# A change to a kernel

A Trainium2 kernel in raw Bass. Each change is traced through the code before it is run; then its result is given, and at the end why.

## The inputs

From the reference program:

~~~python
kernel_name = 'mk_sandwich_d1_jaxref_r2_2f6a4d'
~~~

The reference program's inputs, by name, type and shape:

~~~text
L0_attn_x: float32 [8, 1024, 512]
L0_attn_A: float32 [128, 128]
L0_attn_B_w: float32 [128, 512]
L0_attn_B_b: float32 [128]
L0_attn_C_w: float32 [512, 128]
L0_attn_C_b: float32 [512]
L0_attn_D_w: float32 [512, 512]
L0_attn_D_b: float32 [512]
L0_attn_s_w1: float32 [256, 512]
L0_attn_s_b1: float32 [256]
L0_attn_s_w2: float32 [128, 256]
L0_attn_s_b2: float32 [128]
L0_attn_g_w: float32 [512, 512]
L0_attn_g_b: float32 [512]
L0_ffn_Ws1: float32 [512, 256]
L0_ffn_Ws2: float32 [256, 512]
L0_ffn_W1: float32 [8, 512, 256]
L0_ffn_W2: float32 [8, 256, 512]
L0_ffn_Wr: float32 [512, 8]
~~~

## The kernel

This version passes the check below. Parts that the changes do not touch are left out, as marked.

~~~python
from contextlib import ExitStack
import concourse.bass as bass
from concourse import mybir
ALU = mybir.AluOpType
ACT = mybir.ActivationFunctionType
AX = mybir.AxisListType
F32 = mybir.dt.float32
F32R = mybir.dt.float32r
# ... lines 9 to 14 stand in the diff
    NE, _, FH = W1.shape
    KD = D // P
    KF = FH // P
    L = T // P
    MS = 4
    NM = L // MS
    assert NS == P and D == 512 and FH == 256 and L == 8 and T == P * L
    x_v = x.rearrange("b (c j) d -> b c j d", j=L)
    out_v = out.rearrange("b (c j) d -> b c j d", j=L)
    x1_dram = nc.dram_tensor("x1_scratch", [NB, T, D], F32).ap()
    x1_v = x1_dram.rearrange("b (c j) d -> b c j d", j=L)
    with ExitStack() as ctx:
        def sb(name, shape, dt=F32):
            return ctx.enter_context(nc.sbuf_tensor(name, shape, dt))
        def sem(name):
            return ctx.enter_context(nc.semaphore(name))
        def pair(name, cols):
            return sb(name + "_hi", [P, cols], F32R), sb(name + "_lo", [P, cols], F32R)
        s1_w = pair("s1w", KD * FH)
        s2_w = pair("s2w", KF * NS)
        b_w = pair("bw", KD * NS)
        c_w = pair("cw", D)
# ... lines 37 to 45 stand in the diff
        xin = sb("xin", [P, L, D])
        xres = sb("xres", [P, L, D])
        work = sb("work", [P, L, D])
        xT_hi = sb("xT_hi", [P, L, KD, P], F32R)
        xT_lo = sb("xT_lo", [P, L, KD, P], F32R)
        x2T_hi = sb("x2T_hi", [P, MS, KD, P], F32R)
        x2T_lo = sb("x2T_lo", [P, MS, KD, P], F32R)
        h1_hi = sb("h1_hi", [P, KF, MS * P], F32R)
        h1_lo = sb("h1_lo", [P, KF, MS * P], F32R)
        h2_hi = sb("h2_hi", [P, KF, MS * P], F32R)
        h2_lo = sb("h2_lo", [P, KF, MS * P], F32R)
# ... lines 57 to 60 left out
        hs_hi = sb("hs_hi", [P, 2, P], F32R)
        hs_lo = sb("hs_lo", [P, 2, P], F32R)
# ... lines 63 to 69 stand in the diff
        st6 = sb("st6", [P, 4, 6])
        mv1 = sb("mv1", [P, L, 2])
# ... lines 72 to 75 left out
        mvx = sb("mvx", [P, L, 2])
        rsx = sb("rsx", [P, L])
# ... lines 78 to 96 stand in the diff
                    ft_hi=L, sig_ok=NM * KF, s_ok=NM,
# ... lines 98 to 104 stand in the diff
        lo_pool = sem("weights_lo_pool")
        pw_mm = sem("pw_mm")
# ... lines 107 to 116 stand in the diff
            "pr", "h", "hr", "hr1", "y", "acc")}
        def body_at(name, b, i=0):
            k = BODY[name]
            return b * k + (k if k == 16 else i + 1)
# ... lines 121 to 128 left out
        raw = {"s1": work_f[:, 0:KD * FH], "b": work_f[:, KD * FH:KD * (FH + NS)],
               "s2": u[:, MS:MS + KF, :].rearrange("p a b -> p (a b)"),
# ... lines 131 to 151 stand in the diff
        at = {k: apt[:, i, :] for i, k in enumerate(POW)}
        idx = {k: i for i, k in enumerate(POW)}
# ... lines 154 to 165 left out
        LAST_BANKS = dict(zip(range(MS, L), (TM[2], TM[0], *TR)))
        def z_bank(rep, j):
            return LAST_BANKS[j] if rep == NB else tm_bank(f"z{j}")
        def ft_bank(rep, j):
# ... lines 170 to 181 stand in the diff
        def slot(ring, name):
            size, order = ring
# ... lines 184 to 197 left out
        def fm_bank(name):
            return FM[slot(FM_RING, name)]
        def tr_bank(name):
            return TR[slot(TR_RING, name)]
        def hf_row(name):
            return hf[:, slot(HF_RING, name), :]
        def wait_free(eng, ring, name, b, rep, freed):
            prev, back = before(ring, name, rep)
            if prev is None:
                return
            batch_of = b + (back + shift(prev))
            item = int(prev[1]) if len(prev) == 2 else KF * int(prev[1]) + int(prev[2])
            sem_name = freed[prev[0]]
# ... lines 211 to 219 stand in the diff
        q_h = [work[:, 5, i * FH:(i + 1) * FH].rearrange("p (f n) -> p f n", n=P) for i in range(2)]
        q_small = work[:, 6, :]
        q_mv, q_rs, q_d = q_small[:, 0:2], q_small[:, 2:3], q_small[:, 3:4]
        q_lg, q_mx, q_pr = q_small[:, 8:16], q_small[:, 16:24], q_small[:, 24:24 + NE]
        q_wr = xres[:, 0, 0:KD * NE].rearrange("p (k n) -> p k n", n=NE)
# ... lines 225 to 227 left out
        q_w2 = [rows(xin, 2).rearrange("p (k n) -> p k n", n=D), rows(xin, 6).rearrange("p (k n) -> p k n", n=D)]
        q_s1 = rows(xres, 2).rearrange("p (k n) -> p k n", n=FH)
        q_s2 = rows(xres, 4).rearrange("p (k n) -> p k n", n=D)
        x1_t = x1_dram.rearrange("b t d -> (b t) d")
        out_t = out.rearrange("b t d -> (b t) d")
        def take(eng, name, n=1):
            eng.wait_ge(EDGE[name], n)
            eng.sem_inc(EDGE[name], -n)
        def if_routed(eng):
            eng.wait_ge(flag_ok, 1)
# ... lines 238 to 240 left out
        def _(eng):
            def load(name, src, n):
                eng.dma_start(raw[name] if name in ("c", "r") else kt(raw[name], n), src).then_inc(w_ld[name], 16)
# ... lines 244 to 249 left out
            eng.dma_start(PA, A).then_inc(w_ld["a"], 16)
            eng.dma_start(at[1], AT).then_inc(w_ld["a"], 16)
            eng.dma_start(ident[:, :], eye).then_inc(w_ld["a"], 16)
            load("s1", tiles(s1T), FH)
            eng.wait_ge(lo_pool, LO_POOL["constants"])
            for row, src, dst in BIAS_ROWS:
                eng.dma_start(dst[row:row + 1, :], src[None, :]).then_inc(w_ld["bias"], 16)
            load_x(0, 1)
            load("b", tiles(BwT), NS)
            load("s2", tiles(s2T), NS)
            with nc.allow_non_contiguous_dma(reason="bias columns"):
                eng.dma_start(b_col[:, 0:2], s1b.rearrange("(k p) -> p k", p=P)).then_inc(w_ld["small"], 16)
                eng.dma_start(b_col[:, 2:3], s2b.rearrange("(k p) -> p k", p=P)).then_inc(w_ld["small"], 16)
                eng.dma_start(b_col[:, 3:4], Bb.rearrange("(k p) -> p k", p=P)).then_inc(w_ld["small"], 16)
            load("g", tiles(gwT), D)
            load("d", tiles(DwT), D)
            load("c", CwT, D)
# ... lines 267 to 274 stand in the diff
                    for m in range(NM):
                        load_x(b + 1, m)
                if rep == 0:
                    eng.wait_ge(lo_pool, LO_POOL["d"])
                for m in range(NM):
                    js = slice(m * MS, (m + 1) * MS)
                    if rep > 0:
                        if m == NM - 1:
# ... lines 283 to 285 left out
                        if m < NM - 1:
# ... lines 287 to 311 left out
            with if_routed(eng):
# ... lines 313 to 316 left out
                with eng.Fori(0, NT) as t:
                    eng.dma_start(q_x1, x1_t[bass.ts(t, P), :]).then_inc(EDGE["x_in"], 16)
# ... lines 319 to 326 left out
                    eng.dma_start(out_t[bass.ts(t, P), :], q_o).then_inc(EDGE["o_st"], 16)
                    take(eng, "o_st", 16)
        @block.tensor
        def _(eng):
# ... lines 331 to 334 left out
            def power(i):
                if i == 0:
                    eng.wait_ge(w_ld["a"], 3 * 16)
# ... lines 338 to 340 left out
                eng.matmul(SC[:, 0:P], lhsT, rhs, start=True, stop=True).then_inc(pw_mm, 1)
            def scan_step(b, rep, i):
                if i == 0:
                    eng.wait_ge(S["u_ok"], prep_at("u_ok", b, NM - 1))
                else:
                    eng.wait_ge(S["scan_ok"], body_at("scan_ok", b, i - 1))
# ... lines 347 to 360 left out
                m.then_inc(S["scan_done"], 1)
            def G(b, rep, j, steps={}):
# ... lines 363 to 365 left out
                for k in range(KD):
                    m = mm3(ps, (xT_hi[:, j, k, :], xT_lo[:, j, k, :]),
                            [w[:, k * D:(k + 1) * D] for w in g_w], False, k == KD - 1)
                    if k == KD - 1:
                        m.then_inc(S["g_done"], 1)
                    if k in steps:
                        scan_step(b, rep, steps[k])
            def Y(b, rep, j):
# ... lines 374 to 379 left out
                eng.wait_ge(S["hs_hi_ok"], body_at("hs_hi_ok", b, j))
                eng.wait_ge(S["hs_lo_ok"], body_at("hs_lo_ok", b, j))
                mm3(ps, (hs_hi[:, j % 2, :], hs_lo[:, j % 2, :]), [w[:, :] for w in c_w], False, True)\
                    .then_inc(S["y_done"], 1)
# ... lines 384 to 387 left out
            def T(b, rep, j):
                wait_free(eng, TR_RING, f"t{j}", b, rep, TR_FREED)
                eng.wait_ge(S["xn2_ok"], body_at("xn2_ok", b, j))
                transposes(tr_bank(f"t{j}"), work[:, j, :]).then_inc(S["t_done"], 1)
# ... lines 392 to 398 left out
            def W1f(b, rep, m, f):
                name = f"w{m}{f}"
                i = b + shift(name)
                if f == 0:
                    eng.wait_ge(S["t_hi"], body_at("t_hi", i, m * MS + MS - 1))
                    eng.wait_ge(S["t_lo"], body_at("t_lo", i, m * MS + MS - 1))
                wait_free(eng, FM_RING, name, b, rep, FM_FREED)
                for k in range(KD):
                    o = k * FH + f * P
# ... lines 408 to 428 stand in the diff
                if s == 0:
                    eng.wait_ge(S["h2hi_ok"], body_at("h2hi_ok", i, KF * m + KF - 1))
                    eng.wait_ge(S["h2lo_ok"], body_at("h2lo_ok", i, KF * m + KF - 1))
                if rep < NB or j < MS + 2:
                    wait_free(eng, TM_RING, f"z{j}", b, rep, TM_FREED)
                else:
                    eng.wait_ge(S["t_lo"], body_at("t_lo", i, L - 1))
# ... lines 436 to 442 stand in the diff
                if f == 0:
                    eng.wait_ge(S["ft_hi"], prep_at("ft_hi", b + 1, m * MS + MS - 1))
                    eng.wait_ge(S["ft_lo"], prep_at("ft_lo", b + 1, m * MS + MS - 1))
                wait_free(eng, FM_RING, name, b, rep, FM_FREED)
                js = slice(m * MS, (m + 1) * MS)
                for k in range(KD):
                    o = k * FH + f * P
                    r = mm3(fm_bank(name)[:, :], [w[:, o:o + P] for w in s1_w],
                            (xT_hi[:, js, k, :], xT_lo[:, js, k, :]), k == 0, k == KD - 1)
                r.then_inc(S["h_done"], 1)
            def B(b, rep, m):
                js = slice(m * MS, (m + 1) * MS)
                wait_free(eng, FM_RING, f"b{m}", b, rep, FM_FREED)
# ... lines 456 to 459 left out
            def SG(b, rep, m):
                wait_free(eng, FM_RING, f"s{m}", b, rep, FM_FREED)
                ps = fm_bank(f"s{m}")[:, :]
                for f in range(KF):
                    hi, lo = [w[:, f * NS:(f + 1) * NS] for w in s2_w]
                    eng.wait_ge(S["h1hi_ok"], prep_at("h1hi_ok", b + 1, KF * m + f))
                    eng.matmul(ps, hi, h1_hi[:, f, :], start=(f == 0), stop=False)
                    eng.matmul(ps, lo, h1_hi[:, f, :], start=False, stop=False)
                    eng.wait_ge(S["h1lo_ok"], prep_at("h1lo_ok", b + 1, KF * m + f))
                    r = eng.matmul(ps, hi, h1_lo[:, f, :], start=False, stop=(f == KF - 1))
                r.then_inc(S["s_done"], 1)
            def tail_and_scan(b, rep):
# ... lines 472 to 479 left out
                W1f(*a, 1, 0)
                scan_step(*a, 2)
# ... lines 482 to 488 stand in the diff
                W2(*a, 5)
# ... lines 490 to 496 stand in the diff
            def body(b, rep):
                a = (b, rep)
# ... lines 499 to 533 left out
                if prep:
                    FT(*a, 6)
# ... lines 536 to 544 stand in the diff
                    W2(*a, 2)
                    H(*a, 1, 0)
# ... lines 547 to 550 left out
                    B(*a, 1)
# ... lines 552 to 561 stand in the diff
                    W2(*a, 2)
                    T(*a, 7)
                    W2(*a, 3)
            def parts_of(name, lo, lo_at):
                eng.wait_ge(hi_ok, HI[name])
# ... lines 567 to 609 left out
            eng.wait_ge(hi_ok, HI["g"])
# ... lines 611 to 629 stand in the diff
                for f in range(KF):
                    for k in range(KD):
                        r = eng.matmul(TM[0][:, f * P:(f + 1) * P], w1[:, k, f * P:(f + 1) * P], q_xT[:, k, :],
                                       start=(k == 0), stop=(k == KD - 1))
                r.then_inc(EDGE["h"], 1)
                take(eng, "hr")
                for f in range(KF):
                    r = eng.matmul(TM[1][:, :], q_h[1][:, f, :], w2[:, f, :], start=(f == 0), stop=(f == KF - 1))
                r.then_inc(EDGE["y"], 1)
                take(eng, "acc")
            with if_routed(eng):
                take(eng, "ws_in", 48)
                with eng.Fori(0, NT) as t:
# ... lines 643 to 647 left out
                    r.then_inc(EDGE["lg"], 1)
# ... lines 649 to 656 left out
        def _(eng):
            def high_part(name):
                load = "bias" if name in ("by", "bg") else name
                eng.wait_ge(w_ld[load], 16 * (len(BIAS_ROWS) if load == "bias" else 1))
                eng.activation(PARTS[name][0], raw[name], ACT.Copy).then_inc(hi_ok, 1)
            def copy_power(i):
                eng.wait_ge(pw_mm, i + 1)
                eng.activation(POWERS[i][0], SC[:, 0:P], ACT.Copy).then_inc(pw_cp, 1)
            def gate(b, rep, j):
                eng.wait_ge(S["g_done"], body_at("g_done", b, j))
# ... lines 667 to 669 left out
                elif rep == 0 and j in (0, 2, 3, 4):
                    eng.wait_ge(*{0: (lo_pool, LO_POOL["s1"]), 2: (lo_dve, LO_DVE["b"]), 3: (lo_pool, LO_POOL["c"]),
                                  4: (lo_pool, LO_POOL["f2"])}[j])
                eng.activation(work[:, j, :], tm_bank(f"g{j}")[:, :], ACT.Sigmoid).then_inc(S["gate_ok"], 1)
            def hs(b, rep, j):
                if j < L - 1:
                    eng.wait_ge(S["scan_ok"], body_at("scan_ok", b, 5 + j))
                if j >= 2:
                    eng.wait_ge(S["y_done"], body_at("y_done", b, j - 2))
                src = u[:, j, :] if j < L - 1 else carry[:, 1:P + 1]
                eng.activation(hs_hi[:, j % 2, :], src, ACT.Copy).then_inc(S["hs_hi_ok"], 1)
# ... lines 681 to 689 stand in the diff
                eng.wait_ge(S["ft_done"], prep_at("ft_done", b + 1, j))
                if rep >= 0:
                    eng.wait_ge(S["y_done"], body_at("y_done", b, j))
                eng.activation(xT_hi[:, j, :, :], ft_bank(rep, j)[:, :].rearrange("p (k n) -> p k n", n=P), ACT.Copy)\
                   .then_inc(S["ft_hi"], 1)
            def hidden(b, rep, m, f):
                name = f"w{m}{f}"
                i = b + shift(name)
                eng.wait_ge(S["w1_done"], body_at("w1_done", i, KF * m + f))
                wait_free(eng, HF_RING, name, b, rep, HF_FREED)
# ... lines 700 to 710 stand in the diff
                wait_free(eng, HF_RING, name, b, rep, HF_FREED)
                eng.activation(hf_row(name), fm_bank(name)[:, :], ACT.Sigmoid, bias=b_col[:, f:f + 1])\
                   .then_inc(S["sig_ok"], 1)
            def s_gate(b, rep, m):
                eng.wait_ge(S["s_done"], prep_at("s_done", b + 1, m))
                if m or rep >= 0:
                    eng.wait_ge(S["u_ok"], prep_at("u_ok", b + 1 if m else b, (m - 1) % NM))
                eng.activation(sg[:, :], fm_bank(f"s{m}")[:, :], ACT.Sigmoid, bias=b_col[:, 2:3])\
                   .then_inc(S["s_ok"], 1)
            def zn(b, rep, j):
                eng.wait_ge(S["z_nm"], body_at("z_nm", b + shift(f"z{j}"), j))
                eng.activation(work[:, j, :], z_bank(rep, j)[:, :], ACT.Identity, bias=nmz[:, j:j + 1],
                               scale=rsz[:, j:j + 1]).then_inc(S["zn_ok"], 1)
            def tail_and_scan(b, rep):
                a = (b, rep)
                tail = rep > 0
                gate(*a, 0)
                if tail:
                    hidden(*a, 1, 0)
# ... lines 730 to 736 stand in the diff
                    zn(*a, 5)
                hs(*a, 0)
                hs(*a, 1)
                if tail:
                    zn(*a, 6)
                gate(*a, 3)
                if tail:
                    zn(*a, 7)
            def body(b, rep):
# ... lines 746 to 767 left out
                t_hi(*a, 2)
# ... lines 769 to 771 left out
                t_hi(*a, 3)
# ... lines 773 to 778 left out
                    ft_hi(*a, 6)
# ... lines 780 to 786 stand in the diff
                    zn(*a, 1)
                    sig(*a, 1, 0)
                    t_hi(*a, 6)
# ... lines 790 to 792 left out
                    t_hi(*a, 7)
# ... lines 794 to 800 stand in the diff
                    zn(*a, 0)
                    t_hi(*a, 7)
                    zn(*a, 1)
                    zn(*a, 2)
            eng.wait_ge(lo_pool, LO_POOL["constants"])
# ... lines 806 to 809 left out
            high_part("s1")
# ... lines 811 to 820 left out
            eng.wait_ge(w_ld["small"], 3 * 16)
# ... lines 822 to 841 left out
            high_part("c")
            high_part("f1")
            sig(*a, 1, 1)
            copy_power(21)
            high_part("f2")
# ... lines 847 to 853 stand in the diff
                tail_and_scan(b, 1)
                body(b, 1)
            tail_and_scan(NB - 1, NB - 1)
            body(NB - 1, NB - 1)
# ... lines 858 to 867 stand in the diff
                take(eng, "h")
# ... lines 869 to 872 left out
            with if_routed(eng):
                with eng.Fori(0, NT) as t:
                    take(eng, "tr")
                    eng.activation(q_xT, TR[0][:, :].rearrange("p (k n) -> p k n", n=P), ACT.Copy).then_inc(EDGE["xt"], 1)
                    take(eng, "d")
                    eng.activation(q_d, q_d, ACT.Exp).then_inc(EDGE["e"], 1)
# ... lines 879 to 882 left out
        def _(eng):
            def link(ins):
                ins.then_inc(chain, 1)
                eng.wait_ge(chain, 1)
                eng.sem_inc(chain, -1)
# ... lines 888 to 890 left out
            def ln1_stats(n, j):
# ... lines 892 to 894 left out
                if j % MS == MS - 1:
                    m = j // MS
                    js = slice(m * MS, (m + 1) * MS)
                    eng.tensor_scalar(ve1[:, js], mv1[:, js, 1], EPS, None, ALU.add).then_inc(S["l1_var"], 1)
            def ln1_norm(n, j):
                eng.wait_ge(S["l1_rs"], prep_at("l1_rs", n, j // MS))
                eng.tensor_scalar(xin[:, j, :], xin[:, j, :], mv1[:, j, 0:1], rs1[:, j:j + 1],
                                  ALU.subtract, ALU.mult).then_inc(S["xn_ok"], 1)
            def scan_add(b, rep, i):
                eng.wait_ge(S["scan_done"], body_at("scan_done", b, i))
                if i == 0:
                    if rep > 0:
                        eng.wait_ge(S["hs_hi_ok"], body_at("hs_hi_ok", b - 1, L - 1))
# ... lines 908 to 914 left out
                r.then_inc(S["scan_ok"], 1)
            def hs_low(b, rep, j):
                eng.wait_ge(S["hs_hi_ok"], body_at("hs_hi_ok", b, j))
# ... lines 918 to 920 left out
            def attn(b, rep, j):
                eng.wait_ge(S["y_done"], body_at("y_done", b, j))
                eng.wait_ge(S["gate_ok"], body_at("gate_ok", b, j))
# ... lines 924 to 927 left out
                eng.tensor_scalar(rsv[:, j:j + 1], mvv[:, j, 1:2], EPS, None, ALU.add).then_inc(S["v_var"], 1)
            def attn_norm(b, rep, j):
                eng.wait_ge(S["v_rs"], body_at("v_rs", b, j))
                eng.tensor_scalar(work[:, j, :], work[:, j, :], mvv[:, j, 0:1], rsv[:, j:j + 1],
                                  ALU.subtract, ALU.mult).then_inc(S["vn_ok"], 1)
            def x1_stats(b, rep, j):
                eng.wait_ge(S["x1_ok"], body_at("x1_ok", b, j))
                stats(xres[:, j, :], 2, mvx[:, j, :])
                eng.tensor_scalar(rsx[:, j:j + 1], mvx[:, j, 1:2], EPS, None, ALU.add).then_inc(S["x1_var"], 1)
            def x1_norm(b, rep, j):
                eng.wait_ge(S["x1_rs"], body_at("x1_rs", b, j))
                eng.tensor_scalar(work[:, j, :], xres[:, j, :], mvx[:, j, 0:1], rsx[:, j:j + 1],
                                  ALU.subtract, ALU.mult).then_inc(S["xn2_ok"], 1)
# ... lines 941 to 943 left out
            def t_low(b, rep, j):
                eng.wait_ge(S["t_hi"], body_at("t_hi", b, j))
                low_of(x2T_lo[:, j % MS, :, :], tr_bank(f"t{j}"), x2T_hi[:, j % MS, :, :]).then_inc(S["t_lo"], 1)
# ... lines 947 to 949 left out
            def h1(b, rep, m, f):
# ... lines 951 to 953 left out
                eng.scalar_tensor_tensor(out=h, in0=fm_bank(name)[:, :], scalar=b_col[:, f:f + 1], in1=h,
                                         op0=ALU.add, op1=ALU.mult).then_inc(S["h1_ok"], 1)
                eng.wait_ge(S["h1_ok"], prep_at("h1_ok", b + 1, i))
                if m or rep >= 0:
                    eng.wait_ge(S["s_done"], prep_at("s_done", b + 1 if m else b, (m - 1) % NM))
                eng.tensor_copy(h1_hi[:, f, :], h).then_inc(S["h1hi_ok"], 1)
            def u_of(b, rep, m):
                eng.wait_ge(S["s_ok"], prep_at("s_ok", b + 1, m))
                eng.wait_ge(S["b_done"], prep_at("b_done", b + 1, m))
                if rep >= 0:
                    eng.wait_ge(S["hs_hi_ok"], body_at("hs_hi_ok", b, min(m * MS + MS - 1, L - 2)))
                js = slice(m * MS, (m + 1) * MS)
                eng.scalar_tensor_tensor(out=u[:, js, :].rearrange("p a b -> p (a b)"), in0=fm_bank(f"b{m}")[:, :],
                                         scalar=b_col[:, 3:4], in1=sg[:, :], op0=ALU.add, op1=ALU.mult)\
                   .then_inc(S["u_ok"], 1)
            def h2(b, rep, m, f):
                name = f"w{m}{f}"
                i = b + shift(name)
                eng.wait_ge(S["sq_ok"], body_at("sq_ok", i, KF * m + f))
                if m:
                    eng.wait_ge(S["w2_done"], body_at("w2_done", i, m * MS - 1))
# ... lines 975 to 989 stand in the diff
                stats(z_bank(rep, j)[:, :], 3, mvz[:, j, :])
                eng.tensor_scalar(rsz[:, j:j + 1], mvz[:, j, 1:2], EPS, None, ALU.add).then_inc(S["z_var"], 1)
            def z_shift(b, rep, j):
                i = b + shift(f"z{j}")
                eng.wait_ge(S["z_rs"], body_at("z_rs", i, j))
                eng.scalar_tensor_tensor(out=nmz[:, j:j + 1], in0=mvz[:, j, 0:1], scalar=-1.0, in1=rsz[:, j:j + 1],
                                         op0=ALU.mult, op1=ALU.mult).then_inc(S["z_nm"], 1)
            def tail_and_scan(b, rep):
                a = (b, rep)
                tail, prep = rep > 0, rep + 1 < NB
# ... lines 1000 to 1033 left out
                if tail:
# ... lines 1035 to 1039 left out
                if tail:
# ... lines 1041 to 1043 left out
                    ln1_stats(b + 1, 6)
                if tail:
# ... lines 1046 to 1053 stand in the diff
            def body(b, rep):
                a = (b, rep)
# ... lines 1056 to 1125 left out
                if prep:
# ... lines 1127 to 1129 left out
                    z_stats(*a, 1)
                    z_shift(*a, 0)
# ... lines 1132 to 1138 stand in the diff
                    z_shift(*a, 2)
                    z_stats(*a, 3)
# ... lines 1141 to 1144 left out
                else:
# ... lines 1146 to 1150 left out
                    t_low(*a, 6)
                    z_shift(*a, 0)
# ... lines 1153 to 1164 stand in the diff
                ln1_stats(0, j)
# ... lines 1166 to 1176 left out
            low_part(eng, "s2").then_inc(lo_dve, 1)
            eng.wait_ge(w_ld["small"], 3 * 16)
# ... lines 1179 to 1184 left out
            eng.wait_ge(hi_ok, HI["bg"])
            for row, _, raw_row in BIAS_ROWS:
                if row % 64:
                    dst = (bias_y if raw_row is brow else bias_g)[row:row + 1, :]
                    r = eng.tensor_tensor(dst, raw_row[row:row + 1, :], dst.bitcast(F32), ALU.subtract)
# ... lines 1190 to 1194 left out
            h1(*a, 1, 0)
            h1(*a, 1, 1)
# ... lines 1197 to 1232 stand in the diff
                eng.tensor_scalar(q_rs, q_mv[:, 1:2], EPS, None, ALU.add).then_inc(EDGE["var"], 1)
                take(eng, "rs")
                return eng.tensor_scalar(dst, src, q_mv[:, 0:1], q_rs, ALU.subtract, ALU.mult)
            with if_routed(eng):
                with eng.Fori(0, NT) as t:
                    take(eng, "x_in", 16)
                    routed_norm(q_xn, q_x1).then_inc(EDGE["xn"], 1)
                    take(eng, "lg")
                    link(eng.tensor_copy(q_lg, SC[:, 0:NE]))
                    link(eng.max(q_mx, q_lg))
                    eng.tensor_tensor(q_d, q_mx[:, 1:2], q_mx[:, 0:1], ALU.subtract).then_inc(EDGE["d"], 1)
# ... lines 1244 to 1248 left out
                    eng.memset(flag[:, 2:3], 0.0).then_inc(EDGE["pr"], 1)
# ... lines 1250 to 1258 left out
                    eng.tensor_tensor(q_o, q_xn, q_x1, ALU.add).then_inc(EDGE["o_ok"], 1)
        @block.gpsimd
        def _(eng):
            eng.memset(brow, 0.0)
            eng.memset(grow, 0.0)
            eng.memset(negh[:, :], -0.5).then_inc(lo_pool, 1)
            eng.wait_ge(lo_pool, LO_POOL["constants"])
# ... lines 1266 to 1277 left out
            def z_rs(b, j):
                eng.wait_ge(S["z_var"], body_at("z_var", b, j))
                power(rsz[:, j:j + 1], rsz[:, j:j + 1], 1).then_inc(S["z_rs"], 1)
            def x1(b, j):
# ... lines 1282 to 1285 left out
                eng.tensor_tensor(xres[:, j, :], work[:, j, :], xres[:, j, :], ALU.add).then_inc(S["x1_ok"], 1)
            def outs(b, j):
                eng.wait_ge(S["zn_ok"], body_at("zn_ok", b, j))
                eng.tensor_tensor(work[:, j, :], work[:, j, :], xres[:, j, :], ALU.add).then_inc(S["out_ok"], 1)
            def h1_low(n, m, f):
                name, i = f"h{m}{f}", KF * m + f
                eng.wait_ge(S["h1hi_ok"], prep_at("h1hi_ok", n, i))
                eng.tensor_tensor(h1_lo[:, f, :], hf_row(name), h1_hi[:, f, :].bitcast(F32),
                                  ALU.subtract).then_inc(S["h1lo_ok"], 1)
            def h2_low(b, m, f):
                name, i = f"w{m}{f}", KF * m + f
                eng.wait_ge(S["h2hi_ok"], body_at("h2hi_ok", b, i))
                eng.tensor_tensor(h2_lo[:, f, :], hf_row(name), h2_hi[:, f, :].bitcast(F32),
                                  ALU.subtract).then_inc(S["h2lo_ok"], 1)
            def tail(b, ln1):
# ... lines 1301 to 1347 left out
            low_part(eng, "s1").then_inc(lo_pool, 1)
            ln1_rs(0, 1)
            h1_low(0, 0, 0)
            h1_low(0, 0, 1)
# ... lines 1352 to 1358 stand in the diff
            body(0, 0)
            with eng.Fori(1, NB - 1) as b:
                tail(b - 1, b + 1)
                body(b, 1)
# ... lines 1363 to 1370 stand in the diff
                    power(q_rs, q_rs, 1).then_inc(EDGE["rs"], 1)
def kernel(**inputs):
# ... lines 1373 to 1394 left out
~~~

## The check

Each version is built for the chip and then run in the instruction-level simulator with its race detector on. The run must end, and the outputs must be finite and agree with the reference within bounds. A version can fail by a data race, a semaphore race, a deadlock, NaN or inf, wrong values, a read of memory that it has not written, or a refusal by the build. The simulator fills memory that was never written with NaN and refuses most reads of bytes that still belong to an earlier tile.

## Change 1, to the kernel above

~~~diff
--- before.py
+++ after.py
@@ -9,6 +9,7 @@
 I32 = mybir.dt.int32
 P = 128
 EPS = 1e-5
+ROUTE_GAP = 16.5
 def build(nc, x, A, AT, BwT, Bb, CwT, Cb, DwT, Db, s1T, s1b, s2T, s2b, gwT, gb, Ws1, Ws2, W1, W2, Wr, eye, out):
     NB, T, D = x.shape
     NS = A.shape[0]
@@ -37,9 +38,7 @@
         d_w = pair("dw", KD * D)
         g_w = pair("gw", KD * D)
         f1_w = pair("f1w", KD * FH)
-        RC = 2 * NE
-        f2_hi = sb("f2w_hi", [P, KD * RC + KF * D], F32R)
-        f2_lo = sb("f2w_lo", [P, KF * D], F32R)
+        f2_w = pair("f2w", KF * D)
         ones2 = sb("ones2", [P, P], F32R)
         bias_y = sb("bias_y", [P, D], F32R)
         bias_g = sb("bias_g", [P, D], F32R)
@@ -63,7 +62,6 @@
         POW = [1, 2, 3, 4, 5, 6, 7, 8, 16, 24, 32, 64, 96, 128, 256, 384, 512]
         apt = sb("apt", [P, len(POW), P])
         ident = sb("ident", [P, P])
-        comb = sb("comb", [RC, NE])
         b_col = sb("b_col", [P, 4])
         negh = sb("negh", [P, MS])
         first_sigmoid = sb("first_sigmoid", [P, 1])
@@ -78,19 +76,19 @@
         mvz = sb("mvz", [P, L, 2])
         rsz = sb("rsz", [P, L])
         nmz = sb("nmz", [P, L])
-        lgt = sb("lgt", [P, MS * NE])
-        mx8 = sb("mx8", [P, MS, 8])
-        dif = sb("dif", [P, NB * L])
+        wr = sb("wr", [P, KD, NE])
+        wr_gap = sb("wr_gap", [P, KD, NE, NE])
+        gap_max = sb("gap_max", [P, 1])
         flag = sb("flag", [P, 4])
         flag_i = sb("flag_i", [P, 1], I32)
         TR = [ctx.enter_context(nc.psum_tensor(f"TR{i}", [P, 512], F32)) for i in range(2)]
         TM = [ctx.enter_context(nc.psum_tensor(f"TM{i}", [P, 512], F32)) for i in range(3)]
         FM = [ctx.enter_context(nc.psum_tensor(f"FM{i}", [P, 512], F32)) for i in range(2)]
         SC = ctx.enter_context(nc.psum_tensor("SC", [P, 512], F32))
-        BODY = dict(g_done=L, scan_done=12, y_done=L, t_done=L, w1_done=NM * KF, r_done=NM, rt_done=NM, w2_done=L,
-                    gate_ok=L, hs_hi_ok=L, t_hi=L, relu_ok=NM * KF, sq_ok=NM * KF, lg_ok=NM, zn_ok=L,
+        BODY = dict(g_done=L, scan_done=12, y_done=L, t_done=L, w1_done=NM * KF, w2_done=L,
+                    gate_ok=L, hs_hi_ok=L, t_hi=L, relu_ok=NM * KF, sq_ok=NM * KF, zn_ok=L,
                     scan_ok=12, hs_lo_ok=L, v_ok=L, v_var=L, vn_ok=L, x1_var=L, xn2_ok=L, t_lo=L, h2hi_ok=NM * KF,
-                    z_var=L, z_nm=L, top_ok=NM,
+                    z_var=L, z_nm=L,
                     v_rs=L, x1_ok=L, x1_rs=L, h2lo_ok=NM * KF, z_rs=L, out_ok=L,
                     xres_ld0=16, xres_ld1=16, x1_st0=16, x1_st1=16, out_st0=16, out_st1=16)
         PREP = dict(ft_done=L, h_done=NM * KF, b_done=NM, s_done=NM,
@@ -98,7 +96,7 @@
                     l1_var=NM, xn_ok=L, ft_lo=L, h1_ok=NM * KF, h1hi_ok=NM * KF, u_ok=NM,
                     l1_rs=NM, h1lo_ok=NM * KF, xin_ld0=16, xin_ld1=16)
         S = {n: sem(n) for n in (*BODY, *PREP)}
-        w_ld = {n: sem("ld_" + n) for n in ("a", "comb", "small", "s1", "b", "s2", "bias", "g", "d", "c", "f1", "f2", "r")}
+        w_ld = {n: sem("ld_" + n) for n in ("a", "small", "s1", "b", "s2", "bias", "g", "d", "c", "f1", "f2", "r")}
         chain = sem("dve_chain")
         hi_ok = sem("weights_hi")
         lo_dve = sem("weights_lo_dve")
@@ -107,10 +105,8 @@
         pw_cp = sem("pw_cp")
         last_out = sem("last_outs")
         last_st = sem("last_stores")
-        exp_ok = sem("exp_ok")
-        chain_end = sem("chain_end")
-        flag_dve = sem("flag_dve")
-        flag_pool = sem("flag_pool")
+        gap_ok = sem("router_gap_squared")
+        gap_sum = sem("router_gap_summed")
         flag_ok = sem("flag_ok")
         EDGE = {n: sem("routed_" + n) for n in (
             "x_in", "o_ok", "o_st", "w_in0", "w_in1", "w_free", "ws_in", "var", "rs", "xn", "tr", "xt", "lg", "d", "e",
@@ -131,21 +127,16 @@
                "by": brow, "bg": grow,
                "g": xres_f[:, KD * D:2 * KD * D], "d": xres_f[:, 0:KD * D], "c": work_f[:, 3 * D:4 * D],
                "f1": work_f[:, 4 * D:4 * D + KD * FH], "f2": work_f[:, 6 * D:6 * D + KF * D],
-               "r": lgt[:, :]}
+               "r": wr[:, :, :]}
         BIAS_ROWS = [(0, Cb, brow), (32, Cb, brow), (64, Db, brow), (96, Db, brow), (0, gb, grow), (32, gb, grow)]
         def kt(ap, n):
             return ap.rearrange("p (k n) -> p k n", n=n)
-        R_hi = f2_hi[:, 0:KD * RC].rearrange("p (k c) -> p k c", c=RC)
-        F2H = f2_hi[:, KD * RC:]
         PARTS = {"s1": s1_w, "b": b_w, "s2": s2_w, "by": (bias_y, bias_y), "bg": (bias_g, bias_g), "g": g_w, "d": d_w,
-                 "c": c_w, "f1": f1_w}
+                 "c": c_w, "f1": f1_w, "f2": f2_w}
         PARTS = {n: (hi[:, :], lo[:, :]) for n, (hi, lo) in PARTS.items()}
-        PARTS["f2"] = (F2H, f2_lo[:, :])
-        PARTS["r"] = (R_hi[:, :, 0:NE], R_hi[:, :, NE:RC])
-        raw["r"] = kt(raw["r"], NE)
         HI = {n: i + 1 for i, n in enumerate(PARTS)}
         LO_DVE = {n: i + 1 for i, n in enumerate(["constants", "b", "s2", "biases"])}
-        LO_POOL = {n: i + 1 for i, n in enumerate(["constants", "s1", "g", "d", "c", "f1", "f2", "r"])}
+        LO_POOL = {n: i + 1 for i, n in enumerate(["constants", "s1", "g", "d", "c", "f1", "f2"])}
         def low_part(eng, name):
             eng.wait_ge(hi_ok, HI[name])
             return eng.tensor_tensor(PARTS[name][1], raw[name], PARTS[name][0].bitcast(F32), ALU.subtract)
@@ -170,12 +161,12 @@
             return FIRST_BANKS[j % len(FIRST_BANKS)] if rep < 0 else tr_bank(f"f{j}")
         TM_RING = (3, ["g0", "g1", "z4", "z5", "g2", "z6", "z7", "g3", "y0", "g4", "y1", "g5", "y2", "g6", "y3", "g7",
                        "y4", "y5", "y6", "y7", "z0", "z1", "z2", "z3"])
-        FM_RING = (2, ["w10", "w11", "r1", "h00", "h01", "b0", "s0", "w00", "w01", "r0", "h10", "h11", "b1", "s1"])
+        FM_RING = (2, ["w10", "w11", "h00", "h01", "b0", "s0", "w00", "w01", "h10", "h11", "b1", "s1"])
         TR_RING = (2, ["f0", "t0", "f1", "t1", "f2", "f3", "t2", "t3", "f4", "f5", "f6", "f7", "t4", "t5", "t6", "t7"])
-        HF_RING = (2, ["w10", "w11", "r1", "h00", "h01", "w00", "w01", "r0", "h10", "h11"])
+        HF_RING = (2, ["w10", "w11", "h00", "h01", "w00", "w01", "h10", "h11"])
         for size, order in (TM_RING, FM_RING, TR_RING, HF_RING):
             assert len(order) % size == 0
-        TAIL = {"w10", "w11", "r1", "z4", "z5", "z6", "z7"}
+        TAIL = {"w10", "w11", "z4", "z5", "z6", "z7"}
         PREPS = {"f", "h", "b", "s"}
         def shift(name):
             return -1 if name in TAIL else 1 if name[0] in PREPS else 0
@@ -211,9 +202,9 @@
             at = prep_at if sem_name in PREP else body_at
             eng.wait_ge(S[sem_name], at(sem_name, batch_of, item))
         TM_FREED = {"g": "gate_ok", "y": "v_ok", "z": "zn_ok"}
-        FM_FREED = {"w": "relu_ok", "r": "top_ok", "h": "h1_ok", "b": "u_ok", "s": "s_ok"}
+        FM_FREED = {"w": "relu_ok", "h": "h1_ok", "b": "u_ok", "s": "s_ok"}
         TR_FREED = {"t": "t_lo", "f": "ft_lo"}
-        HF_FREED = {"w": "h2lo_ok", "r": "rt_done", "h": "h1lo_ok"}
+        HF_FREED = {"w": "h2lo_ok", "h": "h1lo_ok"}
         NT = NB * L
         q_x1, q_xn, q_acc, q_o = (work[:, i, :] for i in range(4))
         q_xT = work[:, 4, :].rearrange("p (k n) -> p k n", n=P)
@@ -267,8 +258,6 @@
             load("f1", tiles(Ws1), FH)
             load("f2", tiles(Ws2), D)
             load("r", tiles(Wr), NE)
-            for row in (0, NE):
-                eng.dma_start(comb[row:row + NE, :], eye[0:NE, 0:NE]).then_inc(w_ld["comb"], 16)
             def one_pass(b, rep):
                 if rep + 1 < NB:
                     eng.wait_ge(S["ft_done"], prep_at("ft_done", b, L - 1))
@@ -408,21 +397,12 @@
                     r = mm3(fm_bank(name)[:, :], [w[:, o:o + P] for w in f1_w],
                             (x2T_hi[:, :, k, :], x2T_lo[:, :, k, :]), k == 0, k == KD - 1)
                 r.then_inc(S["w1_done"], 1)
-            def R(b, rep, m):
-                wait_free(eng, FM_RING, f"r{m}", b, rep, FM_FREED)
+            def router_gap():
+                eng.wait_ge(gap_ok, 1)
                 for k in range(KD):
-                    w = f2_hi[:, k * RC:k * RC + P]
-                    eng.matmul(fm_bank(f"r{m}")[:, :], w, x2T_hi[:, :, k, :], start=(k == 0), stop=False)
-                    r = eng.matmul(fm_bank(f"r{m}")[:, :], w, x2T_lo[:, :, k, :], start=False, stop=(k == KD - 1))
-                r.then_inc(S["r_done"], 1)
-            def RT(b, rep, m):
-                i = b + shift(f"r{m}")
-                eng.wait_ge(S["lg_ok"], body_at("lg_ok", i, m))
-                lg = hf_row(f"r{m}")[0:RC, :]
-                for s in range(MS):
-                    r = eng.matmul(fm_bank(f"r{m}")[:, s * NE:(s + 1) * NE], lg[:, s * P:(s + 1) * P], comb[:, :],
-                                   start=True, stop=True)
-                r.then_inc(S["rt_done"], 1)
+                    m = eng.matmul(SC[:, P:P + NE * NE], ones2[:, :].bitcast(F32),
+                                   wr_gap[:, k, :, :].rearrange("p a b -> p (a b)"), start=(k == 0), stop=(k == KD - 1))
+                m.then_inc(gap_sum, 1)
             def W2(b, rep, j):
                 m, s = divmod(j, MS)
                 i = b + shift(f"z{j}")
@@ -436,7 +416,7 @@
                 for f in range(KF):
                     c = slice(s * P, (s + 1) * P)
                     r = mm3(z_bank(rep, j)[:, :], (h2_hi[:, f, c], h2_lo[:, f, c]),
-                            (F2H[:, f * D:(f + 1) * D], f2_lo[:, f * D:(f + 1) * D]), f == 0, f == KF - 1)
+                            [w[:, f * D:(f + 1) * D] for w in f2_w], f == 0, f == KF - 1)
                 r.then_inc(S["w2_done"], 1)
             def H(b, rep, m, f):
                 name = f"h{m}{f}"
@@ -482,7 +462,6 @@
                 W1f(*a, 1, 1)
                 scan_step(*a, 3)
                 G(*a, 1, {2: 4, 3: 5})
-                R(*a, 1)
                 scan_step(*a, 6)
                 W2(*a, 4)
                 scan_step(*a, 7)
@@ -490,7 +469,6 @@
                 G(*a, 2, {2: 8, 3: 9})
                 W2(*a, 6)
                 scan_step(*a, 10)
-                RT(*a, 1)
                 W2(*a, 7)
                 scan_step(*a, 11)
                 G(*a, 3)
@@ -536,9 +514,7 @@
                 if prep:
                     W1f(*a, 0, 1)
                     FT(*a, 7)
-                    R(*a, 0)
                     T(*a, 4)
-                    RT(*a, 0)
                     W2(*a, 0)
                     W2(*a, 1)
                     T(*a, 5)
@@ -552,10 +528,8 @@
                     SG(*a, 1)
                 else:
                     W1f(*a, 0, 1)
-                    R(*a, 0)
                     T(*a, 4)
                     T(*a, 5)
-                    RT(*a, 0)
                     W2(*a, 0)
                     T(*a, 6)
                     W2(*a, 1)
@@ -611,19 +585,17 @@
             eng.wait_ge(lo_pool, LO_POOL["g"])
             eng.wait_ge(lo_dve, LO_DVE["biases"])
             tail_and_scan(0, 0)
-            eng.wait_ge(w_ld["comb"], 2 * 16)
-            eng.wait_ge(hi_ok, HI["r"])
-            eng.wait_ge(lo_pool, LO_POOL["r"])
+            eng.wait_ge(hi_ok, HI["f2"])
+            eng.wait_ge(lo_pool, LO_POOL["f2"])
             body(0, 0)
             with eng.Fori(1, NB - 1) as b:
                 tail_and_scan(b, 1)
                 body(b, 1)
             tail_and_scan(NB - 1, NB - 1)
+            router_gap()
             body(NB - 1, NB - 1)
             for f in range(KF):
                 W1f(NB, NB, 1, f)
-            R(NB, NB, 1)
-            RT(NB, NB, 1)
             for j in range(MS, L):
                 W2(NB, NB, j)
             def routed_ffn(w1, w2):
@@ -681,9 +653,9 @@
             def t_hi(b, rep, j):
                 eng.wait_ge(S["t_done"], body_at("t_done", b, j))
                 if j == 0 and rep > 0:
-                    eng.wait_ge(S["r_done"], body_at("r_done", b - 1, NM - 1))
+                    eng.wait_ge(S["w1_done"], body_at("w1_done", b - 1, KF * NM - 1))
                 elif j % MS == 0 and j:
-                    eng.wait_ge(S["r_done"], body_at("r_done", b, j // MS - 1))
+                    eng.wait_ge(S["w1_done"], body_at("w1_done", b, KF * (j // MS) - 1))
                 eng.activation(x2T_hi[:, j % MS, :, :], tr_bank(f"t{j}")[:, :].rearrange("p (k n) -> p k n", n=P),
                                ACT.Copy).then_inc(S["t_hi"], 1)
             def ft_hi(b, rep, j):
@@ -700,11 +672,6 @@
                 eng.activation(hf_row(name), fm_bank(name)[:, :], ACT.Relu).then_inc(S["relu_ok"], 1)
                 eng.wait_ge(S["relu_ok"], body_at("relu_ok", i, KF * m + f))
                 eng.activation(hf_row(name), hf_row(name), ACT.Square).then_inc(S["sq_ok"], 1)
-            def lg(b, rep, m):
-                name = f"r{m}"
-                eng.wait_ge(S["r_done"], body_at("r_done", b + shift(name), m))
-                wait_free(eng, HF_RING, name, b, rep, HF_FREED)
-                eng.activation(hf_row(name)[0:RC, :], fm_bank(name)[0:RC, :], ACT.Copy).then_inc(S["lg_ok"], 1)
             def sig(b, rep, m, f):
                 name = f"h{m}{f}"
                 eng.wait_ge(S["h_done"], prep_at("h_done", b + 1, KF * m + f))
@@ -730,7 +697,6 @@
                     hidden(*a, 1, 1)
                 gate(*a, 1)
                 if tail:
-                    lg(*a, 1)
                     zn(*a, 4)
                 gate(*a, 2)
                 if tail:
@@ -780,7 +746,6 @@
                 if prep:
                     hidden(*a, 0, 1)
                     ft_hi(*a, 7)
-                    lg(*a, 0)
                     t_hi(*a, 4)
                     zn(*a, 0)
                     t_hi(*a, 5)
@@ -794,7 +759,6 @@
                     s_gate(*a, 1)
                 else:
                     hidden(*a, 0, 1)
-                    lg(*a, 0)
                     t_hi(*a, 4)
                     t_hi(*a, 5)
                     t_hi(*a, 6)
@@ -847,7 +811,6 @@
             copy_power(22)
             s_gate(*a, 1)
             copy_power(23)
-            high_part("r")
             tail_and_scan(0, 0)
             body(0, 0)
             with eng.Fori(1, NB - 1) as b:
@@ -858,10 +821,6 @@
             hidden(NB, NB, 1, 0)
             zn(NB - 1, NB - 1, 3)
             hidden(NB, NB, 1, 1)
-            lg(NB, NB, 1)
-            eng.wait_ge(S["top_ok"], body_at("top_ok", NB - 1, NM - 1))
-            eng.wait_ge(chain_end, 1)
-            eng.activation(dif[:, :], dif[:, :], ACT.Exp).then_inc(exp_ok, 1)
             for j in range(MS, L):
                 zn(NB, NB, j)
             def routed_ffn():
@@ -975,15 +934,17 @@
                 elif rep > 0:
                     eng.wait_ge(S["w2_done"], body_at("w2_done", i - 1, L - 1))
                 eng.tensor_copy(h2_hi[:, f, :], hf_row(name)).then_inc(S["h2hi_ok"], 1)
-            def top(b, rep, m):
-                i = b + shift(f"r{m}")
-                eng.wait_ge(S["rt_done"], body_at("rt_done", i, m))
-                link(eng.tensor_copy(lgt[:, :], fm_bank(f"r{m}")[:, 0:MS * NE]))
-                for s in range(MS):
-                    r = eng.max(mx8[:, s, :], lgt[:, s * NE:(s + 1) * NE])
-                r.then_inc(S["top_ok"], 1)
-                eng.wait_ge(S["top_ok"], body_at("top_ok", i, m))
-                link(eng.tensor_tensor(dif[:, bass.ds(i * L + m * MS, MS)], mx8[:, :, 1], mx8[:, :, 0], ALU.subtract))
+            def router_gap():
+                eng.wait_ge(w_ld["r"], 16)
+                link(eng.tensor_tensor(wr_gap[:, :, :, :], wr[:, :, :].unsqueeze(3).to_broadcast([P, KD, NE, NE]),
+                                       wr[:, :, :].unsqueeze(2).to_broadcast([P, KD, NE, NE]), ALU.subtract))
+                eng.tensor_tensor(wr_gap[:, :, :, :], wr_gap[:, :, :, :], wr_gap[:, :, :, :], ALU.mult)\
+                   .then_inc(gap_ok, 1)
+            def route_flag():
+                eng.wait_ge(gap_sum, 1)
+                link(eng.tensor_reduce(gap_max[:, :], SC[:, P:P + NE * NE], AX.X, ALU.max))
+                eng.tensor_scalar(flag_i[:, :], gap_max[:, :], ROUTE_GAP * ROUTE_GAP / D, None, ALU.is_ge)\
+                   .then_inc(flag_ok, 1)
             def z_stats(b, rep, j):
                 i = b + shift(f"z{j}")
                 eng.wait_ge(S["w2_done"], body_at("w2_done", i, j))
@@ -1046,8 +1007,6 @@
                     z_shift(*a, 7)
                 if prep:
                     ln1_stats(b + 1, 7)
-                if tail:
-                    top(*a, 1)
                 if prep:
                     for j in range(MS):
                         ln1_norm(b + 1, j)
@@ -1132,7 +1091,6 @@
                     x1_norm(*a, 7)
                     z_shift(*a, 1)
                     t_low(*a, 5)
-                    top(*a, 0)
                     h1(*a, 1, 0)
                     z_stats(*a, 2)
                     t_low(*a, 6)
@@ -1153,12 +1111,10 @@
                     z_stats(*a, 1)
                     t_low(*a, 7)
                     z_shift(*a, 1)
-                    top(*a, 0)
                     z_stats(*a, 2)
                     z_shift(*a, 2)
                     z_stats(*a, 3)
             eng.memset(carry[:, 0:1], 0.0)
-            eng.memset(flag[:, 0:1], 0.0)
             eng.memset(ones2[:, :].bitcast(F32), 1.0).then_inc(lo_dve, 1)
             a = (-1, -1)
             for j in range(MS):
@@ -1197,36 +1153,26 @@
             eng.wait_ge(pw_mm, 23)
             u_of(*a, 1)
             tail_and_scan(0, 0)
-            eng.wait_ge(lo_pool, LO_POOL["r"])
+            eng.wait_ge(lo_pool, LO_POOL["f2"])
             body(0, 0)
             with eng.Fori(1, NB - 1) as b:
                 tail_and_scan(b, 1)
                 body(b, 1)
+            router_gap()
             tail_and_scan(NB - 1, NB - 1)
             body(NB - 1, NB - 1)
             h2(NB, NB, 1, 0)
             z_shift(NB - 1, NB - 1, 3)
             h2(NB, NB, 1, 1)
-            top(NB, NB, 1)
-            eng.memset(flag[:, 1:2], 0.0).then_inc(chain_end, 1)
             for j in range(MS, L):
                 z_stats(NB, NB, j)
                 if j > MS:
                     z_shift(NB, NB, j - 1)
-            eng.wait_ge(exp_ok, 1)
-            eng.tensor_scalar(dif[:, :], dif[:, :], 1.0, None, ALU.add).then_inc(flag_dve, 1)
-            eng.wait_ge(flag_dve, 1)
-            eng.reciprocal(dif[:, :], dif[:, :]).then_inc(flag_dve, 1)
-            eng.wait_ge(flag_dve, 2)
-            eng.tensor_scalar(dif[:, :], dif[:, :], 1.0, None, ALU.is_ge).then_inc(flag_dve, 1)
-            eng.wait_ge(flag_dve, 3)
-            eng.tensor_reduce(flag[:, 0:1], dif[:, :], AX.X, ALU.max).then_inc(flag_dve, 1)
             z_shift(NB, NB, L - 1)
             for j in (L - 2, L - 1):
                 eng.wait_ge(S["zn_ok"], body_at("zn_ok", NB - 1, j))
                 eng.tensor_tensor(work[:, j, :], work[:, j, :], xres[:, j, :], ALU.add).then_inc(last_out, 1)
-            eng.wait_ge(flag_pool, 1)
-            eng.tensor_copy(flag_i[:, :], flag[:, 1:2]).then_inc(flag_ok, 1)
+            route_flag()
             def routed_norm(dst, src):
                 link(eng.bn_stats(st6[:, 0, :], src))
                 link(eng.bn_aggr(q_mv, st6[:, 0, :]))
@@ -1352,7 +1298,7 @@
             low_part(eng, "g").then_inc(lo_pool, 1)
             h1_low(0, 1, 0)
             h1_low(0, 1, 1)
-            for name in ("d", "c", "f1", "f2", "r"):
+            for name in ("d", "c", "f1", "f2"):
                 low_part(eng, name).then_inc(lo_pool, 1)
             ln1_rs(1, 0)
             ln1_rs(1, 1)
@@ -1363,8 +1309,6 @@
             tail(NB - 2, None)
             body(NB - 1, NB - 1)
             tail(NB - 1, None)
-            eng.wait_ge(flag_dve, 4)
-            eng.partition_all_reduce(flag[:, 1:2], flag[:, 0:1], P, bass.bass_isa.ReduceOp.max).then_inc(flag_pool, 1)
             with if_routed(eng):
                 with eng.Fori(0, 2 * NT) as t:
                     take(eng, "var")
~~~

### Trace

1. The diff, hunk by hunk.
- `ROUTE_GAP = 16.5` is added. The packed `f2_hi`/`f2_lo` become `f2_w`. `comb`, `lgt`, `mx8` and `dif` go; `wr`, `wr_gap` and `gap_max` come.
- The counters `r_done`, `rt_done`, `lg_ok` and `top_ok` go, with `exp_ok`, `chain_end`, `flag_dve`, `flag_pool` and the `comb` load. `gap_ok` and `gap_sum` come.
- `PARTS`, `HI` and `LO_POOL` lose "r". `FM_RING`, `HF_RING`, `TAIL` and the FREED tables lose r0 and r1.
- PE: `R` and `RT` go, and `router_gap` writes `SC[:, P:P + NE * NE]` after the last `tail_and_scan`.
- ACT: `lg` and the final Exp go, and `t_hi` waits on `w1_done`.
- DVE: `top` and the flag chain go; `router_gap` and `route_flag` come. Pool: the "r" low part and the all-reduce go.

2. Weights. Is `HI["f2"]` still right? `PARTS` runs s1, b, s2, by, bg, g, d, c, f1, f2, so f2 is 10, and `high_part("f2")` is the last high part on ACT. `LO_POOL["f2"]` is 7: constants, s1, g, d, c, f1, f2. PE waits for both before `body(0, 0)`, and `W2` slices `f2_w` by `f * D`, the former `F2H` layout. Closed.

3. x2T reuse. `R` was the last reader of `x2T_hi` and `x2T_lo`, so `t_hi` waited on `r_done`. The remaining reader is `W1f`. For j=0 the wait is now `w1_done` of batch b-1, item 4-1=3; for j=4 it is item 2*1-1=1. Each is the last W1 of its half. `t_low` waits on `t_hi`, so the low half follows.

4. FM ring, now 12 names over 2 banks. w10, h00, b0, w00, h10, b1 use bank 0, and w11, h01, s0, w01, h11, s1 use bank 1. Could an item wait on something issued later? h00 waits for relu of w10, b0 for `h1_ok` of h00, w00 for `u_ok` of half 0, w01 for `s_ok` of half 0, h10 for relu of w00. Each producer precedes on its engine's printed order. The body of `before` is not printed; its filter for absent names is general by its arguments.

5. HF ring, 8 names over 2 rows. h00 follows w10 by `h2lo_ok`, w00 follows h00 by `h1lo_ok`, h10 follows w00 by `h2lo_ok`. `sig(*a, 1, 0)` comes after `zn(*a, 0)`, and W2(0) already needs `h2lo_ok` of both f. No cycle there. In the last pass w10 follows w00 and w11 follows w01.

6. `wr` and its load. `raw["r"]` is `wr[:, :, :]`, shape [P, 4, NE], and `load` takes it uncast for "r". DVE waits `w_ld["r"]` to 16 before reading. The subtract is followed by `link`, so the square reads landed data, and `gap_ok` rides on the square. The broadcast operands need at most three free dims. Both are in SBUF from partition 0.

7. The matmul operands. `ones2` is memset whole to 1.0 and read as F32; `wr_gap` is F32. The product sums over partitions and puts the same value in every output partition, so `flag_i` is set on all of them. Over k the group opens with `start=(k == 0)`. DVE reads after `gap_sum`, and `link` orders `gap_max`.

8. Does the bound change values? The old test was 1/(1+exp(d)) >= 1, met near a logit gap of 16.6. A normalised row has norm at most sqrt(512), so a gap of 16.5 needs a squared weight difference of at least 272.25/512. The new flag therefore includes every case of the old one. A spurious flag only runs the routed loop. Values hold.

9. Removed waits before `if_routed`. `flag_pool` used to put Pool's `tail(NB - 1, None)` before `flag_ok`. Now DVE raises `flag_ok` after zn of 6 and 7 only. The routed loads into `xres` are issued from the sync queue; its final store waits stand in omitted lines, and the verdict does not rest on them.

10. SC bank. On PE the end of the last `tail_and_scan` is `W2(*a, 7)`, `scan_step(*a, 11)`, `G(*a, 3)`, then `router_gap()`. Its only wait is `eng.wait_ge(gap_ok, 1)`. DVE issues that increment before its own `tail_and_scan(NB - 1, NB - 1)`, so it says nothing about the scan of that batch.

11. Who still uses SC? `scan_add` for i=11 waits `scan_done` item 11 and then consumes the scan step's product; `power` and `scan_step` show SC as the scan's sole PSUM bank (the exact columns stand in omitted lines). Between ordinary steps the bank is guarded by `eng.wait_ge(S["scan_ok"], body_at("scan_ok", b, i - 1))`. After step 11 there is no step 12, and that guard is absent.

12. Can `G(*a, 3)` supply the order? g3 is index 7 of `TM_RING`, slot 1, and its predecessor is g2 at index 4. It waits `gate_ok` of g2. ACT issues gate 2 after zn 4, and neither depends on `scan_ok` item 11. The first PE wait seen to carry that is `Y` for j=6, through `hs` with 5+6=11, and it lies in `body`, after `router_gap`. G's few omitted lines print no such wait.

13. Does the column offset P save it? It may keep the bytes apart from 0:P. The Trainium skill's PSUM page says that a TensorE write and a VectorE read in one bank and quadrant collide even at disjoint columns, and that the guard must be by bank. Both accesses cover all four quadrants. G(3)'s stream of matmuls gives DVE time, but elapsed time is no order, and DVE also has tail statistics queued.

14. Later use of SC: `route_flag` reads after `gap_sum`, and the routed `lg` matmuls come after `flag_ok`. Those are ordered.

15. Weighing. Rings, counts, shapes and the bound hold. The one open place is `router_gap` on PE writing the SC bank with nothing ordering it after DVE's read of scan step 11. The forecast is a race on that bank. The doubt is that the bytes are probably disjoint and G(3) usually separates the accesses, so a detector that goes by bytes or by actual overlap would let it through.

Verdict before the run: it fails with a data race (chance of passing: 46 in 100).

### Result

The version failed with a data race.

~~~text
PsumBankConflict: PSUM bank conflict (core 0): DVE READ(SC) and the earlier PE WRITE(SC) both use PSUM bank 7, partitions 0-31, and nothing orders them: the earlier instruction is PE instruction #3719 and engine DVE is only synchronized with PE instructions through #3703.
Prior Instruction I-1890 :  PE Matmult out=[dt.float32@SC_set+128:[[512, 128], [1, 64]]] in=[dt.float32@wr_gap_set+128:[[256, 128], [1, 64]], dt.float32@ones2_set:[[128, 128], [1, 128]]] start_tensor_calc=False stop_tensor_calc=False tile_size=(128, 128) tile_position=(0, 0) 
Current Instruction I-4132 : DVE TensorTensor wait:S[scan_done]>=96 out=[dt.float32@u_set+768:[[1024, 128], [1, 128]]] in=[dt.float32@SC_set:[[512, 128], [1, 128]], dt.float32@u_set+768:[[1024, 128], [1, 128]]] op=AluOpType.add  update:S[scan_ok]++1
~~~

## Trying a fix

Steps 10 to 12 found it: PE #3719 is a `router_gap` matmul into SC bank 7, and I-4132 is `scan_add` item 11, waiting `scan_done` 7*12+12=96. The write must follow that read; `Y` in `body` already waits for it through `hs`, so the call belongs after `body`.

~~~diff
--- before.py
+++ after.py
@@ -593,6 +593,6 @@
                 body(b, 1)
             tail_and_scan(NB - 1, NB - 1)
+            body(NB - 1, NB - 1)
             router_gap()
-            body(NB - 1, NB - 1)
             for f in range(KF):
                 W1f(NB, NB, 1, f)
~~~

ACT's `hs` for j=6 waits `scan_ok` item 11, and PE's `Y` waits `hs_hi_ok`, so the moved matmuls follow DVE's last scan read. No wait is added, and `gap_ok` is raised before DVE's last tail, so no new cycle is visible. `route_flag` still waits `gap_sum`. The remaining risk is a fault the first one hid, mainly around the removed `flag_pool` order or omitted routed loads. Chance of passing: 85 in 100.

The patched version passed the check.

The run confirms that the moved call passes the check; the patched version was not run on a chip. The patch cures the fault with order that the program already had, adding no wait. It gives up issuing `router_gap` ahead of the last `body`. That `Y` stands in `body` rests on left-out lines. A `scan_ok` wait inside `router_gap` is another place to mend.

## Why change 1 failed

Semaphores must order a TensorE write and a VectorE read of one PSUM bank and quadrant, even at disjoint columns. The rule comes from the message and from the Trainium skill's PSUM page. Before the change the router used FM banks, and the printed scan wait on `scan_ok` guarded each next step of a batch. A chip would be harmed whenever the two overlap in time.

The trace in hindsight. The forecast was right. Steps 10 to 13 decided it, and the message confirms the pair, the bank and the batch-end position.
Step 9 is false in "after zn of 6 and 7 only": `route_flag` also waits `gap_sum`, and DVE passed its earlier `w2_done` waits first.
Step 11 says `scan_step` shows SC as the scan's bank; the printed part of `scan_step` shows only waits and increments, so this rested on left-out lines. The message supplies SC itself, with columns 0-127.
Step 12's "first PE wait" for `Y` of j=6 rests on the unprinted `body` order; the patched version leans on the same order, and its pass bears out that a wait which carries the read's order comes within `body`, but not which wait is the first to do so. Steps 4 and 9 also lean on omitted lines.
The doubt in step 15 is settled: the checker goes by bank, not bytes. G(3) did not put the DVE read first in the run: the message gives the PE write as the earlier access and the DVE read as the later one.

To carry over. When a change puts a new TensorE write into a PSUM bank already used by a chain of matmul and VectorE read, check that waits order the write against every read of the chain in the same quadrants, the last one included, since the chain's own guard exists only before its next step; disjoint columns do not help.
